# A change to a kernel

A Trainium2 kernel in raw Bass. Each change is traced through the code before it is run; then its result is given, and at the end why.

## The inputs

From the reference program:

~~~python
kernel_name = 'mk_seq_preln_d1_jaxref_r4_9ed6d1'
_drawn_inputs = setup_inputs
def setup_inputs(seed: int=0):
    np.random.seed(seed)
    _w = jnp.asarray
    def _L0_attn_setup():
        import jax, jax.numpy as jnp
        import numpy as np
        DIM = 256
        HEADS = 16
        DIM_HEAD = 64
        DIM_INNER = HEADS * DIM_HEAD
        def rms_norm(x, gamma):
            eps = 1e-12
            norm = jnp.maximum(jnp.linalg.norm(x, axis=-1, keepdims=True), eps)
            return x / norm * x.shape[-1] ** 0.5 * (gamma + 1.0)
        key = jax.random.key(seed)
        k1, k2, k3 = jax.random.split(key, 3)
        x = jax.random.normal(k1, (2, 512, DIM), dtype=jnp.float32)
        gamma = jnp.zeros((DIM,), dtype=jnp.float32)
        w_qkv = jax.random.normal(k2, (DIM, DIM_INNER * 3), dtype=jnp.float32) * DIM ** (-0.5)
        w_out = jax.random.normal(k3, (DIM_INNER, DIM), dtype=jnp.float32) * DIM_INNER ** (-0.5)
        return {'x': x, 'gamma': gamma, 'w_qkv': w_qkv, 'w_out': w_out}
    _L0_attn_in = _L0_attn_setup()
    def _L0_ffn_setup():
        import jax, jax.numpy as jnp
        import numpy as np
        NUM_EXPERTS = 8
        TOP_K = 2
        key = jax.random.key(seed)
        ks = jax.random.split(key, 4)
        B, S, H, F = (4, 1024, 256, 1024)
        x = jax.random.normal(ks[0], (B, S, H), dtype=jnp.float32)
        router_w = jax.random.normal(ks[1], (H, NUM_EXPERTS), dtype=jnp.float32) * 0.02
        w1 = jax.random.normal(ks[2], (H, F), dtype=jnp.float32) * 0.02
        b1 = jnp.zeros((F,), dtype=jnp.float32)
        w2 = jax.random.normal(ks[3], (F, H), dtype=jnp.float32) * 0.02
        b2 = jnp.zeros((H,), dtype=jnp.float32)
        return {'x': x, 'router_w': router_w, 'w1': w1, 'b1': b1, 'w2': w2, 'b2': b2}
    _L0_ffn_in = _L0_ffn_setup()
    _d = {'L0_attn_x': _L0_attn_in['x'], 'L0_attn_gamma': _L0_attn_in['gamma'], 'L0_attn_w_qkv': _L0_attn_in['w_qkv'], 'L0_attn_w_out': _L0_attn_in['w_out'], 'L0_ffn_router_w': _L0_ffn_in['router_w'], 'L0_ffn_w1': _L0_ffn_in['w1'], 'L0_ffn_b1': _L0_ffn_in['b1'], 'L0_ffn_w2': _L0_ffn_in['w2'], 'L0_ffn_b2': _L0_ffn_in['b2']}
    _x0 = _d['L0_attn_x']
    _d['L0_attn_x'] = jax.random.normal(jax.random.fold_in(jax.random.key(seed), 1), (8, 512, 256), dtype=_x0.dtype)
    del _x0
    return _d
def setup_inputs(seed=0):
    import zlib
    import numpy as np
    out = dict(_drawn_inputs(seed))
    spreads = {'L0_attn_gamma': (0.0, 0.416), 'L0_ffn_b1': (0.0, 0.1), 'L0_ffn_b2': (0.0, 0.1)}
    factors = {'L0_ffn_router_w': 8.0}
    for name, (base, spread) in spreads.items():
        noise = np.random.default_rng([zlib.crc32(name.encode()), seed]).standard_normal(out[name].shape)
        drawn = base * np.exp(spread * noise) if base else spread * noise
        out[name] = jnp.asarray(drawn.astype(out[name].dtype))
    for name, factor in factors.items():
        out[name] = (out[name] * factor).astype(out[name].dtype)
    return out
~~~

## The kernel

This version passes the check below. Parts that the changes do not touch are left out, as marked.

~~~python
from contextlib import ExitStack
import concourse.bass as bass
from concourse import mybir
F32 = mybir.dt.float32
F32R = mybir.dt.float32r
ALU = mybir.AluOpType
ACT = mybir.ActivationFunctionType
AX = mybir.AxisListType
P = 128
B, SEQ, D = 8, 512, 256
HEADS, DH = 16, 64
INNER = HEADS * DH
FF = 1024
EXPERTS = 8
TT = SEQ // P
KT = D // P
FT = FF // P
PAIRS = HEADS // 2
NPAIR = B * PAIRS
NHEAD = B * HEADS
NUNIT = 2 * NHEAD
SPB = 2 * HEADS
LN_EPS = 1e-5
RMS_EPS = 1e-12
SCALE = DH ** -0.5
FIRST_SLOT = -15
LAST_SLOT = NUNIT + 3
FFN_LN_SLOT = NUNIT - 5
PS_SCORE = (0, 2)
PS_PT = 4
PS_OUT = 6
PS_AUX = 7
PS_UP = (0, 1)
PS_XT = 2
PS_ROUTER = 4
PS_LAST_OUT = 7
PS_DOWN = (5, 6)
def plan_aux():
    plan, index = {}, {}
    def add(slot, *task):
        index[task] = len(index)
        plan.setdefault(slot, []).append((index[task], *task))
    for slot in range(FIRST_SLOT, LAST_SLOT + 1):
        b, rel = divmod(slot, SPB)
# ... lines 45 to 49 left out
            add(slot, "v", (slot + 3) // 8, rel % 8 - 5)
        if slot in (1, 2):
            add(slot, "v", 0, slot - 1)
        if rel in (25, 26) and b + 1 < B:
            add(slot, "xt", b + 1, rel - 25)
        if rel in (25, 26) and 0 <= b:
            add(slot, "out", 2 * b, rel - 25)
        if rel in (1, 2) and 0 < b:
            add(slot, "out", 2 * b - 2, rel + 1)
        if rel in (9, 10, 17, 18) and 0 < b < B:
# ... lines 60 to 63 left out
def layer_kernel(nc, x, gamma_cols, w_qkv, w_out, router_w, w1, b1_cols, w2, b2_rows, ident, out):
    aux_at, aux_index, last_out = plan_aux()
    x_v = x.rearrange("b (p t) d -> b p t d", t=TT)
    out_v = out.rearrange("b (p t) d -> b p t d", t=TT)
    x1_dram = nc.dram_tensor("x1_scratch", (B, P, TT, D), F32, kind="Internal").ap()
# ... lines 69 to 73 left out
    with ExitStack() as ctx:
        def sb(name, shape, dt, scope=ctx):
            return scope.enter_context(nc.sbuf_tensor(name, shape, dt))
        def sem(name):
            return ctx.enter_context(nc.semaphore(name))
        ps = ctx.enter_context(nc.psum_tensor("ps", [P, 8, 512], F32))
# ... lines 80 to 84 left out
        gain = sb("gain", [P, KT], F32)
        gamma_sb = sb("gamma_sb", [P, KT], F32)
        b1_sb = sb("b1_sb", [P, FT], F32)
# ... lines 88 to 101 left out
        xn = sb("xn", [P, TT, D], F32)
        xT = [sb("xT_hi", [P, KT, SEQ], F32R), sb("xT_lo", [P, KT, SEQ], F32R)]
        QL, QH, KH, KL = range(4)
        nat = sb("nat", [P, 4, SEQ], F32R)
        NPROB = 3
# ... lines 107 to 109 left out
        NSTACK = 3
# ... lines 111 to 115 left out
        NATT = 7
# ... lines 117 to 121 left out
        f_x1 = [xin[:, :, :], prob[:, 0, :].rearrange("p (t d) -> p t d", t=TT), xres[:, :, :]]
        f_x2 = xn
        f_xT = [(xT[0], nat[:, 0:2]), (xT[1], nat[:, 2:4])]
        f_h = [prob[:, 1, 0:SEQ], prob[:, 1, SEQ:2 * SEQ], prob[:, 2, 0:SEQ]]
        f_hT = [p[:, :, :, :].rearrange("p a k q -> p (a k) q") for p in pT]
# ... lines 127 to 152 left out
        s_wlo_pool = sem("weights_lo_pool")
# ... lines 154 to 156 left out
        s_pow = sem("powers_ready")
        s_xn = sem("xn_ready")
        s_score = sem("scores_done")
        s_max = sem("rowmax_done")
        s_exp = sem("exp_done")
# ... lines 162 to 166 left out
        s_pv = sem("pv_done")
# ... lines 168 to 173 left out
        s_aux = sem("aux_block_done")
        s_stack = [sem(f"head_stacked{i}") for i in range(NSTACK)]
        s_x1 = sem("x1_stored")
        s_fx1 = [sem(f"f_x1_loaded{i}") for i in range(3)]
        s_fx2 = sem("f_x2_ready")
        s_fxt = sem("f_x2_transposed")
        s_fxthi = sem("f_xT_hi")
        s_fxtlo = sem("f_xT_lo")
# ... lines 182 to 187 left out
        s_up = sem("up_done")
        s_gelu = sem("gelu_done")
        s_hhi = sem("hidden_hi")
        s_hlo = sem("hidden_lo")
        s_down = sem("down_done")
# ... lines 193 to 196 left out
        EARLY_BANKS = (7, 6, 4, 5, 7)
        def aux_bank(block_no):
            return EARLY_BANKS[block_no] if block_no < len(EARLY_BANKS) else PS_AUX
        N_CONST = 5
        N_CHUNKS = 12
        def weight_chunk(i):
            if i < 6:
                cols, k = i // 2, i % 2
                c = slice(cols * INNER, (cols + 1) * INNER)
                return wqkv_v[:, k, c], [w[:, k, c] for w in wqkv]
            if i < 8:
                c = slice((i - 6) * 4, (i - 6) * 4 + 4)
                return wout_v[:, c, :], [w[:, c, :].rearrange("p k n -> p (k n)") for w in wout]
            if i < 10:
                return w1_v[:, i - 8, :], [w[:, i - 8, :] for w in w1s]
            c = slice((i - 10) * 4, (i - 10) * 4 + 4)
            return w2_v[:, c, :], [w[:, c, :].rearrange("p k n -> p (k n)") for w in w2s]
        stage_of = [0, 1, 2, 3, 0, 1] + [3] * (N_CHUNKS - 6)
        nth_in_stage = [stage_of[:i].count(stage_of[i]) for i in range(N_CHUNKS)]
        POOL_CHUNKS = (2, 3)
        slot_of_chunks = {-8: [0, 1, 2, 3], -3: [4, 5], 12: [6], 18: [7]}
        slot_of_chunks.update({NUNIT - 6 + i: [8 + i] for i in range(4)})
        def weight_stage(i):
            return prob[:, stage_of[i], :] if stage_of[i] < NPROB else wstage[:, :]
        def wait_weight_loaded(eng, i):
            eng.wait_ge(s_wload[stage_of[i]], 16 * (nth_in_stage[i] + 1))
        def wait_weight_split(eng, i):
            if i in POOL_CHUNKS:
                eng.wait_ge(s_wlo_pool, i - POOL_CHUNKS[0] + 1)
            else:
                eng.wait_ge(s_wlo, i + 1 - sum(j < i for j in POOL_CHUNKS))
        def load_weight(sp, i):
            if nth_in_stage[i]:
                wait_weight_split(sp, max(j for j in range(i) if stage_of[j] == stage_of[i]))
            sp.dma_start(weight_stage(i), weight_chunk(i)[0]).then_inc(s_wload[stage_of[i]], 16)
        def weight_slots(slot):
            return slot_of_chunks.get(slot, [])
        def ln_task(slot):
            if slot >= FFN_LN_SLOT:
                return (B, slot - FFN_LN_SLOT) if slot - FFN_LN_SLOT < 6 else None
            b, step = divmod(slot - 17, SPB)
            return (b + 1, step) if step < 7 and 0 <= b + 1 < B else None
        def stack_loads_before(slot_of_stack, head):
            return 48 * (head // NSTACK + 1)
        @block.sync
        def _(sp):
# ... lines 243 to 254 left out
            for slot in range(FIRST_SLOT, LAST_SLOT + 1):
                b, rel = divmod(slot, SPB)
                if rel == 24 and b + 2 < B:
                    sp.wait_ge(s_xn, b + 2)
                    sp.dma_start(xin[:, :, :], x_v[b + 2]).then_inc(s_x, 16)
                if rel == 19 and 1 <= b < B:
                    sp.wait_ge(s_aux, aux_index[("out", 2 * b - 1, TT - 1)] + 1)
                    sp.dma_start(x1_dram[b - 1], xres[:, :, :]).then_inc(s_x1, 16)
                if rel == 20 and 0 <= b < B:
                    if b >= 1:
                        sp.wait_ge(s_x1, 16 * b)
                    sp.dma_start(xres[:, :, :], x_v[b]).then_inc(s_xres, 16)
                pair = (slot + 3) // 4
# ... lines 268 to 276 left out
                        sp.dma_start(dst[0:DH, 0:3, :], src[:, QH:KL + 1, :]).then_inc(s_stack[i], 16)
                        sp.dma_start(dst[DH:P, 0:1, :], src[:, QL:QL + 1, :]).then_inc(s_stack[i], 16)
                        sp.dma_start(dst[DH:P, 1:3, :], src[:, KH:KL + 1, :]).then_inc(s_stack[i], 16)
                if slot == FFN_LN_SLOT:
                    sp.wait_ge(s_xn, B)
                    sp.wait_ge(s_x1, 16)
                    sp.dma_start(f_x1[0], x1_dram[0]).then_inc(s_fx1[0], 16)
                for i in weight_slots(slot - 2):
                    if i + 1 in range(7, N_CHUNKS):
                        load_weight(sp, i + 1)
            def load_x1(c):
                sp.dma_start(f_x1[c % 3], x1_dram[c]).then_inc(s_fx1[c % 3], 16)
            def store_out(c, part):
                sp.wait_ge(s_fo, 2 * c + part + 1)
                sp.dma_start(out_v[c][:, 2 * part:2 * part + 2], f_o[:, c % 2, 2 * part:2 * part + 2])\
                    .then_inc(s_out[c % 2], 16)
            sp.wait_ge(s_pt, NUNIT)
            load_x1(1)
            sp.wait_ge(s_score, NUNIT)
# ... lines 296 to 308 left out
        def _(pe):
            def products(dst, stationary, moving, first, last):
                terms = [(0, 0), (1, 0), (0, 1)]
                for n, (i, j) in enumerate(terms):
                    ins = pe.matmul(dst, stationary[i], moving[j], start=first and n == 0,
                                    stop=last and n == len(terms) - 1)
                return ins
            def scores(n):
                head, half = divmod(n, 2)
                i = head % NSTACK
                if half == 0:
                    pe.wait_ge(s_stack[i], stack_loads_before(i, head))
                if n >= 2:
                    pe.wait_ge(s_exp, n - 1)
                for j in range(2):
                    q0 = (2 * half + j) * P
                    dst = ps[:, PS_SCORE[n % 2] + j, :]
                    pe.matmul(dst, stack[:, i, 0, q0:q0 + P], stack[:, i, 1, :], start=True, stop=False)
                    ins = pe.matmul(dst, stack[:, i, 0, q0:q0 + P], stack[:, i, 2, :], start=False, stop=True)
                ins.then_inc(s_score, 1)
            def transpose_prob(n):
                pe.wait_ge(s_prob, n + 1)
                if n >= 1:
                    pe.wait_ge(s_ptlo, n)
                for j in range(2):
                    for k in range(TT):
                        ins = pe.transpose(ps[:, PS_PT + j, k * P:(k + 1) * P],
                                           prob[:, n % NPROB, j * SEQ + k * P:j * SEQ + (k + 1) * P],
                                           identity[:, :])
                ins.then_inc(s_pt, 1)
            def weighted_values(head, part):
                quad = head // 4
                if part == 0:
                    pe.wait_ge(s_ptlo, 2 * head + 2)
                    pe.wait_ge(s_aux, aux_index[("v", quad, 1)] + 1)
                    if head >= 1:
                        pe.wait_ge(s_head, head)
                for k in range(TT):
                    ins = pe.matmul(ps[:, PS_OUT, :], vbuf[:, quad % 2, k, head % 4, :],
                                    pT[part][:, head % 2, k, :], start=part == 0 and k == 0,
                                    stop=part == 1 and k == TT - 1)
                if part == 1:
                    ins.then_inc(s_pv, 1)
            def aux(block_no, kind, *args):
                done = block_no if block_no >= len(EARLY_BANKS) else min(block_no // 2 * 2, 2)
                if done:
                    pe.wait_ge(s_aux, done)
                bank = ps[:, aux_bank(block_no), :]
                if kind == "xt":
                    b, k = args
                    pe.wait_ge(s_xn, b + 1)
                    if b == 0:
                        pe.wait_ge(s_const, 16 * N_CONST)
                    for t in range(TT):
                        ins = pe.transpose(bank[:, t * P:(t + 1) * P], xn[:, t, k * P:(k + 1) * P],
                                           identity[:, :])
                elif kind in "qk":
                    pair, = args
                    base = (kind == "k") * INNER + pair % PAIRS * P
                    wait_weight_split(pe, 1 if kind == "q" else 3)
                    if kind == "k":
                        pe.wait_ge(s_whi, 4)
                    for k in range(KT):
                        ins = products(bank, [w[:, k, base:base + P] for w in wqkv],
                                       [v[:, k, :] for v in xT], k == 0, k == KT - 1)
                elif kind == "v":
                    quad, part = args
                    base = 2 * INNER + quad % (PAIRS // 2) * 4 * DH
                    wait_weight_split(pe, 5)
                    for t in range(2):
                        c = (2 * part + t) * P
                        for k in range(KT):
                            ins = products(bank[:, t * D:(t + 1) * D], [v[:, k, c:c + P] for v in xT],
                                           [w[:, k, base:base + 4 * DH] for w in wqkv], k == 0, k == KT - 1)
                elif kind == "out":
                    half, tile = args
                    wait_weight_split(pe, 7)
                    pe.wait_ge(s_att, 4 * half + 4)
                    for j in range(4):
                        pair = 4 * half + j
                        ins = products(bank[:, 0:D],
                                       [a[:, pair % NATT, tile * P:(tile + 1) * P] for a in attT],
                                       [w[:, pair % PAIRS, :] for w in wout], j == 0, j == 3)
                ins.then_inc(s_auxfull, 1)
            def transpose_x2(c):
                pe.wait_ge(s_fx2, c + 1)
                if c == 0:
                    pe.wait_ge(s_exp, NUNIT)
                else:
                    pe.wait_ge(s_fxtlo, c)
                for k in range(KT):
                    for t in range(TT):
                        ins = pe.transpose(ps[:, PS_XT + k, t * P:(t + 1) * P],
                                           f_x2[:, t, k * P:(k + 1) * P], identity[:, :])
                ins.then_inc(s_fxt, 1)
            def route(c):
                pe.wait_ge(s_fxtlo, c + 1)
                if c >= 1:
                    pe.wait_ge(s_frs, c)
                for k in range(KT):
                    for part in range(2):
                        ins = pe.matmul(ps[0:2 * EXPERTS, PS_ROUTER, :], rw_parts[:, k, :],
                                        f_xT[part][c % 2][:, k, :], start=k == 0 and part == 0,
                                        stop=k == KT - 1 and part == 1)
                ins.then_inc(s_frm, 1)
            def transpose_logits(c):
                pe.wait_ge(s_flt, c + 1)
                for t in range(TT):
                    ins = pe.transpose(ps[:, PS_ROUTER, t * 2 * EXPERTS:(t + 1) * 2 * EXPERTS],
                                       r_logitT[:, t * P:(t + 1) * P], identity[0:2 * EXPERTS, 0:2 * EXPERTS])
                ins.then_inc(s_frt, 1)
            def up(c, f):
                n = c * FT + f
                if n >= 2:
                    pe.wait_ge(s_gelu, n - 1)
                for k in range(KT):
                    ins = products(ps[:, PS_UP[n % 2], :], [w[:, k, f * P:(f + 1) * P] for w in w1s],
                                   [v[c % 2][:, k, :] for v in f_xT], k == 0, k == KT - 1)
                ins.then_inc(s_up, 1)
            def down(c, tile):
                part, t = divmod(tile, 2)
                if c >= 1 and t == 0:
                    pe.wait_ge(s_fy, 2 * (c - 1) + part + 1)
                for f in range(FT):
                    if tile == 0:
                        pe.wait_ge(s_hlo, c * FT + f + 1)
                    ins = products(ps[:, PS_DOWN[part], t * D:(t + 1) * D],
                                   [h[:, f, tile * P:(tile + 1) * P] for h in f_hT],
                                   [w[:, f, :] for w in w2s], f == 0, f == FT - 1)
                if t == 1:
                    ins.then_inc(s_down, 1)
            for slot in range(FIRST_SLOT, LAST_SLOT + 1):
                if 0 <= slot < NUNIT:
                    scores(slot)
                for block_of_aux in aux_at.get(slot, []):
                    aux(*block_of_aux)
                if 0 <= slot - 2 < NUNIT:
                    transpose_prob(slot - 2)
                if slot == NUNIT + 1:
                    transpose_x2(0)
                if 0 <= (slot - 4) // 2 < NHEAD:
                    weighted_values(*divmod(slot - 4, 2))
            route(0)
            wait_weight_split(pe, N_CHUNKS - 1)
            for c in range(B):
                for f in range(FT):
                    up(c, f)
                    if c == 0 and f == 0:
                        transpose_logits(0)
                if c == 0:
                    for block_of_out in last_out:
                        aux(*block_of_out)
                if c + 1 < B:
                    transpose_x2(c + 1)
                down(c, 0)
                down(c, 1)
# ... lines 465 to 471 left out
        def _(act):
            def aux_hi(block_no, kind, *args):
                act.wait_ge(s_auxfull, block_no + 1)
                bank = ps[:, aux_bank(block_no), :]
                if kind == "xt":
                    ins = act.activation(xT[0][:, args[1], :], bank, ACT.Copy, scale=gain[:, args[1]:args[1] + 1])
                elif kind == "q":
                    pair, = args
                    for head in (2 * pair - 2, 2 * pair - 1):
                        if head >= 0:
                            act.wait_ge(s_stack[head % NSTACK], stack_loads_before(head % NSTACK, head))
                    ins = act.activation(nat[:, QH, :], bank, ACT.Copy, scale=SCALE)
                elif kind == "k":
# ... lines 485 to 488 left out
                                         bank.rearrange("p (t h d) -> p t h d", t=2, h=4), ACT.Copy)
                ins.then_inc(s_auxhi, 1)
            def x2_hi(c):
                act.wait_ge(s_fxt, c + 1)
                act.activation(f_xT[0][c % 2][:, :, :], ps[:, PS_XT:PS_XT + 2, :], ACT.Copy).then_inc(s_fxthi, 1)
            for slot in range(FIRST_SLOT, LAST_SLOT + 1):
                if slot == NUNIT + 2:
                    x2_hi(0)
                for i in weight_slots(slot):
                    wait_weight_loaded(act, i)
                    act.activation(weight_chunk(i)[1][0], weight_stage(i), ACT.Copy).then_inc(s_whi, 1)
                for block_of_aux in aux_at.get(slot, []):
                    if block_of_aux[1] != "out":
# ... lines 502 to 515 left out
                if 0 <= n < NUNIT:
                    act.wait_ge(s_max, n + 1)
                    if n >= NPROB:
                        act.wait_ge(s_pt, n - NPROB + 1)
                    for j in range(2):
                        ins = act.activation(prob[:, n % NPROB, j * SEQ:(j + 1) * SEQ],
                                             ps[:, PS_SCORE[n % 2] + j, :], ACT.Exp,
                                             bias=negmax[:, n % 4, j:j + 1], accum_out=rowsum[:, n % 4, j:j + 1])
                    ins.then_inc(s_exp, 1)
            def copy_logits(c):
                act.wait_ge(s_frm, c + 1)
                act.activation(r_logitT[:, :], ps[0:2 * EXPERTS, PS_ROUTER, :], ACT.Copy).then_inc(s_flt, 1)
            def router_exp(c):
                act.wait_ge(s_frs, c + 1)
                act.activation(r_exp[:, :, :], r_shift[:, :, :], ACT.Exp).then_inc(s_fre, 1)
            copy_logits(0)
            for c in range(B):
                for f in range(FT):
                    n = c * FT + f
                    act.wait_ge(s_up, n + 1)
                    if n >= 3:
                        act.wait_ge(s_hlo, n - 2)
                    act.activation(f_h[n % 3], ps[:, PS_UP[n % 2], :], ACT.Gelu_apprx_tanh,
                                   bias=b1_sb[:, f:f + 1]).then_inc(s_gelu, 1)
                if c == 0:
                    router_exp(0)
                if c + 1 < B:
# ... lines 543 to 546 left out
        def _(pool):
            pool.memset(half_pos[:, :], 0.5).then_inc(s_half, 1)
            pool.memset(half_neg[:, :], -0.5).then_inc(s_half, 1)
            pool.wait_ge(s_half, 2)
            def powers(n):
                pool.wait_ge(s_var, n + 1)
                pool.tensor_tensor(ln_std[:, :], ln_mv[:, :, 1], half_pos[:, :], ALU.pow)
                pool.tensor_tensor(ln_rstd[:, :], ln_veps[:, :], half_neg[:, :], ALU.pow).then_inc(s_pow, 1)
            def times(dst, src, scalar):
                return pool.tensor_scalar(dst, src, scalar, 1.0, ALU.mult, ALU.mult)
            for slot in range(FIRST_SLOT, LAST_SLOT + 2):
                n = slot - 1
                if 0 <= n < NUNIT:
                    pool.wait_ge(s_inv, n + 1)
                    for j in range(2):
                        p = prob[:, n % NPROB, j * SEQ:(j + 1) * SEQ]
# ... lines 563 to 567 left out
                for i in weight_slots(slot):
                    if i in POOL_CHUNKS:
                        pool.wait_ge(s_whi, i + 1)
                        hi_part, lo_part = weight_chunk(i)[1]
                        pool.tensor_tensor(lo_part, weight_stage(i), hi_part, ALU.subtract).then_inc(s_wlo_pool, 1)
                pair, r = divmod(slot - 8, 4)
                if r == 0 and 0 <= pair < NPAIR:
                    pool.wait_ge(s_head, 2 * pair + 2)
                    if pair >= NATT:
                        pool.wait_ge(s_aux, aux_index[("out", (pair - NATT) // 4, TT - 1)] + 1)
                    pool.tensor_scalar(attT[0][:, pair % NATT, :], att32[:, :], 1.0, 1.0, ALU.mult, ALU.mult)\
                        .then_inc(s_atthi, 1)
                    pool.wait_ge(s_atthi, pair + 1)
                    pool.tensor_tensor(attT[1][:, pair % NATT, :], att32[:, :], attT[0][:, pair % NATT, :],
                                       ALU.subtract).then_inc(s_att, 1)
            for c in range(B):
                for f in range(FT):
                    n = c * FT + f
                    pool.wait_ge(s_gelu, n + 1)
                    if c >= 1 and f == 0:
                        pool.wait_ge(s_down, 2 * c)
                    pool.tensor_scalar(f_hT[0][:, f, :], f_h[n % 3], 1.0, 1.0, ALU.mult, ALU.mult)\
                        .then_inc(s_hhi, 1)
                    if c == 0 and f == 4:
                        powers(B + 1)
                if c + 2 < B:
                    powers(B + c + 2)
        @block.vector
        def _(dve):
            chain = [0]
            def link(ins):
                chain[0] += 1
                ins.then_inc(s_dve, 1)
                dve.wait_ge(s_dve, chain[0])
            def statistics_step(src, t, last):
                link(dve.bn_stats(ln_stats[:, t, :], src))
                link(dve.bn_aggr(ln_mv[:, t, :], ln_stats[:, t, :]))
                if last:
                    dve.tensor_scalar(ln_veps[:, :], ln_mv[:, :, 1], LN_EPS, None, ALU.add).then_inc(s_var, 1)
            def attention_scale():
                root = float(D) ** 0.5
                link(dve.scalar_tensor_tensor(ln_norm[:, 0, :], ln_std[:, :], root, ln_rstd[:, :],
                                              ALU.mult, ALU.mult))
                link(dve.tensor_scalar(ln_norm[:, 1, :], ln_norm[:, 0, :], RMS_EPS, None, ALU.max))
                link(dve.reciprocal(ln_norm[:, 2, :], ln_norm[:, 1, :]))
                link(dve.scalar_tensor_tensor(ln_scale[:, :], ln_rstd[:, :], root, ln_norm[:, 2, :],
                                              ALU.mult, ALU.mult))
            def normalise(dst, src, t, scale):
                return dve.tensor_scalar(dst, src, ln_mv[:, t, 0:1], scale[:, t:t + 1], ALU.subtract, ALU.mult)
            def lo(dst, full, hi, scale=None):
                if scale is None:
                    return dve.tensor_tensor(dst, full, hi, ALU.subtract)
                return dve.scalar_tensor_tensor(dst, full, scale, hi, ALU.mult, ALU.subtract)
            def aux_done(block_no, kind, *args):
                bank = ps[:, aux_bank(block_no), :]
                if kind == "out":
                    half, tile = args
                    dve.wait_ge(s_auxfull, block_no + 1)
                    if half % 2 == 0:
                        dve.wait_ge(s_xres, 16 * (half // 2 + 1))
                    else:
                        dve.wait_ge(s_aux, aux_index[("out", half - 1, tile)] + 1)
                    dve.tensor_tensor(xres[:, tile, :], bank[:, 0:D], xres[:, tile, :], ALU.add)\
                        .then_inc(s_aux, 1)
                    return
                hi_no = sum(1 for k in range(block_no + 1) if aux_kind[k] != "out")
                dve.wait_ge(s_auxhi, hi_no)
                if kind == "xt":
                    k = args[1]
                    ins = lo(xT[1][:, k, :], bank, xT[0][:, k, :], gain[:, k:k + 1])
                elif kind == "q":
                    ins = lo(nat[:, QL, :], bank, nat[:, QH, :], SCALE)
                elif kind == "k":
                    ins = lo(nat[:, KL, :], bank, nat[:, KH, :])
                else:
                    quad, part = args
                    v = vbuf[:, quad % 2, 2 * part:2 * part + 2, :, :]
                    ins = lo(v[:, :, :, DH:2 * DH], bank.rearrange("p (t h d) -> p t h d", t=2, h=4),
                             v[:, :, :, 0:DH])
                ins.then_inc(s_aux, 1)
            aux_kind = [task[0] for task in aux_index]
            def ffn_stats(c, t):
                if t == 0:
                    dve.wait_ge(s_fx1[c % 3], 16 * (c // 3 + 1))
                statistics_step(f_x1[c % 3][:, t, :], t, t == TT - 1)
            def ffn_normalise(c):
                dve.wait_ge(s_pow, B + c + 1)
                if c >= 1:
                    dve.wait_ge(s_fxt, c)
                for t in range(TT):
                    ins = normalise(f_x2[:, t, :], f_x1[c % 3][:, t, :], t, ln_rstd)
                ins.then_inc(s_fx2, 1)
            def ffn_split(c):
                dve.wait_ge(s_fxthi, c + 1)
                lo(f_xT[1][c % 2][:, :, :], ps[:, PS_XT:PS_XT + 2, :], f_xT[0][c % 2][:, :, :]).then_inc(s_fxtlo, 1)
            for slot in range(FIRST_SLOT, LAST_SLOT + 1):
                n = slot
                if 0 <= n < NUNIT:
                    dve.wait_ge(s_score, n + 1)
# ... lines 667 to 669 left out
                if 0 <= n < NUNIT:
                    dve.wait_ge(s_exp, n + 1)
                    dve.reciprocal(rowinv[:, n % 4, :], rowsum[:, n % 4, :]).then_inc(s_inv, 1)
                for block_of_aux in aux_at.get(slot, []):
                    aux_done(*block_of_aux)
                n = slot - 2
                if 0 <= n < NUNIT:
# ... lines 677 to 679 left out
                        "p k (j q) -> p j k q", j=2) for p in pT]
                    lo(part[1], ps[:, PS_PT:PS_PT + 2, :].rearrange("p j (k q) -> p j k q", k=TT),
                       part[0]).then_inc(s_ptlo, 1)
                if slot == NUNIT + 2:
                    ffn_split(0)
                head, part = divmod(slot - 4, 2)
                if part == 1 and 0 <= head < NHEAD:
                    dve.wait_ge(s_vlo, head + 1)
                    if head >= 2 and head % 2 == 0:
                        dve.wait_ge(s_att, head // 2)
                    dve.tensor_tensor(att32[head % 2 * DH:(head % 2 + 1) * DH, :], ps[0:DH, PS_OUT, :],
                                      vlo_part[:, :], ALU.add).then_inc(s_head, 1)
                if slot == -9:
                    dve.wait_ge(s_const, 16 * N_CONST)
                    dve.tensor_scalar(gain[:, :], gamma_sb[:, :], 1.0, None, ALU.add)
                    link(dve.tensor_copy(rw_parts[:, :, 0:EXPERTS], rw_sb[:, :, :]))
# ... lines 696 to 703 left out
                if task:
# ... lines 705 to 714 left out
                    elif step == 5:
                        dve.wait_ge(s_pow, b + 1)
                        attention_scale()
                    elif step == 6:
                        for t in range(TT):
                            ins = normalise(xn[:, t, :], xb[:, t, :], t, ln_scale)
                        ins.then_inc(s_xn, 1)
            def routing_shift(c):
                dve.wait_ge(s_frt, c + 1)
                logits = ps[:, PS_ROUTER, 0:TT * 2 * EXPERTS].rearrange("p (t e) -> p t e", t=TT)
                link(dve.tensor_copy(r_half[:, :, :], logits[:, :, EXPERTS:]))
                link(dve.tensor_tensor(r_logit[:, :, :], logits[:, :, 0:EXPERTS], r_half[:, :, :], ALU.add))
                link(dve.tensor_reduce(r_max[:, :], r_logit[:, :, :], AX.X, ALU.max))
                dve.tensor_tensor(r_shift[:, :, :], r_logit[:, :, :],
                                  r_max[:, :].unsqueeze(2).broadcast_to((P, TT, EXPERTS)),
                                  ALU.subtract).then_inc(s_frs, 1)
# ... lines 731 to 758 left out
                                                   f_x1[c % 3][:, tile, :], ALU.mult, ALU.add)
                ins.then_inc(s_fo, 1)
            for c in range(B):
                for f in range(FT):
                    n = c * FT + f
                    dve.wait_ge(s_hhi, n + 1)
                    lo(f_hT[1][:, f, :], f_h[n % 3], f_hT[0][:, f, :]).then_inc(s_hlo, 1)
                    if c == 0 and f == 0:
                        routing_shift(0)
                    if c == 0 and 1 <= f <= TT:
                        ffn_stats(1, f - 1)
                    if c == 0 and f == 6:
                        ffn_normalise(1)
                if c == 0:
                    for block_of_out in last_out:
                        aux_done(*block_of_out)
# ... lines 775 to 786 left out
def kernel(**inputs):
# ... lines 788 to 790 left out
    get = lambda name: np.asarray(inputs[name])
# ... lines 792 to 805 left out
    args = [nc.dram_tensor(k, v.shape, mybir.dt.from_np(v.dtype), kind="ExternalInput").ap()
            for k, v in arrays.items()]
    out = nc.dram_tensor("out_y", (B, SEQ, D), F32, kind="ExternalOutput").ap()
# ... lines 809 to 812 left out
~~~

## The check

Each version is built for the chip and then run in the instruction-level simulator with its race detector on. The run must end, and the outputs must be finite and agree with the reference within bounds. A version can fail by a data race, a semaphore race, a deadlock, NaN or inf, wrong values, a read of memory that it has not written, or a refusal by the build. The simulator fills memory that was never written with NaN and refuses most reads of bytes that still belong to an earlier tile.

## Change 1, to the kernel above

~~~diff
--- before.py
+++ after.py
@@ -25,7 +25,8 @@
 SCALE = DH ** -0.5
 FIRST_SLOT = -15
 LAST_SLOT = NUNIT + 3
-FFN_LN_SLOT = NUNIT - 5
+UP_SLOT = NUNIT
+TAIL_UPS = 4
 PS_SCORE = (0, 2)
 PS_PT = 4
 PS_OUT = 6
@@ -50,7 +51,7 @@
             add(slot, "v", (slot + 3) // 8, rel % 8 - 5)
         if slot in (1, 2):
             add(slot, "v", 0, slot - 1)
-        if rel in (25, 26) and b + 1 < B:
+        if rel in (25, 26) and 0 <= b + 1 <= B:
             add(slot, "xt", b + 1, rel - 25)
         if rel in (25, 26) and 0 <= b:
             add(slot, "out", 2 * b, rel - 25)
@@ -213,16 +214,17 @@
             return w2_v[:, c, :], [w[:, c, :].rearrange("p k n -> p (k n)") for w in w2s]
         stage_of = [0, 1, 2, 3, 0, 1] + [3] * (N_CHUNKS - 6)
         nth_in_stage = [stage_of[:i].count(stage_of[i]) for i in range(N_CHUNKS)]
-        POOL_CHUNKS = (2, 3)
+        POOL_CHUNKS = (2, 3, 8, 9, 10, 11)
         slot_of_chunks = {-8: [0, 1, 2, 3], -3: [4, 5], 12: [6], 18: [7]}
-        slot_of_chunks.update({NUNIT - 6 + i: [8 + i] for i in range(4)})
+        slot_of_chunks.update({NUNIT - 7: [8], NUNIT - 6: [9], NUNIT - 4: [10], NUNIT - 2: [11]})
+        HIDDEN_SLOTS = [UP_SLOT + 2, UP_SLOT + 3]
         def weight_stage(i):
             return prob[:, stage_of[i], :] if stage_of[i] < NPROB else wstage[:, :]
         def wait_weight_loaded(eng, i):
             eng.wait_ge(s_wload[stage_of[i]], 16 * (nth_in_stage[i] + 1))
         def wait_weight_split(eng, i):
             if i in POOL_CHUNKS:
-                eng.wait_ge(s_wlo_pool, i - POOL_CHUNKS[0] + 1)
+                eng.wait_ge(s_wlo_pool, POOL_CHUNKS.index(i) + 1)
             else:
                 eng.wait_ge(s_wlo, i + 1 - sum(j < i for j in POOL_CHUNKS))
         def load_weight(sp, i):
@@ -232,10 +234,12 @@
         def weight_slots(slot):
             return slot_of_chunks.get(slot, [])
         def ln_task(slot):
-            if slot >= FFN_LN_SLOT:
-                return (B, slot - FFN_LN_SLOT) if slot - FFN_LN_SLOT < 6 else None
             b, step = divmod(slot - 17, SPB)
-            return (b + 1, step) if step < 7 and 0 <= b + 1 < B else None
+            return (b + 1, step) if step < 7 and 0 <= b + 1 <= B else None
+        def aux_of(slot):
+            blocks = aux_at.get(slot, [])
+            cut = len(blocks) if slot < 0 else 1
+            return blocks[:cut], blocks[cut:]
         def stack_loads_before(slot_of_stack, head):
             return 48 * (head // NSTACK + 1)
         @block.sync
@@ -257,6 +261,10 @@
                 if rel == 24 and b + 2 < B:
                     sp.wait_ge(s_xn, b + 2)
                     sp.dma_start(xin[:, :, :], x_v[b + 2]).then_inc(s_x, 16)
+                if rel == 24 and b + 2 == B:
+                    sp.wait_ge(s_xn, B)
+                    sp.wait_ge(s_x1, 16)
+                    sp.dma_start(f_x1[0], x1_dram[0]).then_inc(s_fx1[0], 16)
                 if rel == 19 and 1 <= b < B:
                     sp.wait_ge(s_aux, aux_index[("out", 2 * b - 1, TT - 1)] + 1)
                     sp.dma_start(x1_dram[b - 1], xres[:, :, :]).then_inc(s_x1, 16)
@@ -277,12 +285,8 @@
                         sp.dma_start(dst[0:DH, 0:3, :], src[:, QH:KL + 1, :]).then_inc(s_stack[i], 16)
                         sp.dma_start(dst[DH:P, 0:1, :], src[:, QL:QL + 1, :]).then_inc(s_stack[i], 16)
                         sp.dma_start(dst[DH:P, 1:3, :], src[:, KH:KL + 1, :]).then_inc(s_stack[i], 16)
-                if slot == FFN_LN_SLOT:
-                    sp.wait_ge(s_xn, B)
-                    sp.wait_ge(s_x1, 16)
-                    sp.dma_start(f_x1[0], x1_dram[0]).then_inc(s_fx1[0], 16)
-                for i in weight_slots(slot - 2):
-                    if i + 1 in range(7, N_CHUNKS):
+                for i in weight_slots(slot - 1):
+                    if 6 < i + 1 < N_CHUNKS:
                         load_weight(sp, i + 1)
             def load_x1(c):
                 sp.dma_start(f_x1[c % 3], x1_dram[c]).then_inc(s_fx1[c % 3], 16)
@@ -356,7 +360,10 @@
                 bank = ps[:, aux_bank(block_no), :]
                 if kind == "xt":
                     b, k = args
-                    pe.wait_ge(s_xn, b + 1)
+                    if b < B:
+                        pe.wait_ge(s_xn, b + 1)
+                    else:
+                        pe.wait_ge(s_fx2, 1)
                     if b == 0:
                         pe.wait_ge(s_const, 16 * N_CONST)
                     for t in range(TT):
@@ -390,19 +397,22 @@
                                        [a[:, pair % NATT, tile * P:(tile + 1) * P] for a in attT],
                                        [w[:, pair % PAIRS, :] for w in wout], j == 0, j == 3)
                 ins.then_inc(s_auxfull, 1)
+            def wait_x2_split(c):
+                if c == 0:
+                    pe.wait_ge(s_aux, aux_index[("xt", B, KT - 1)] + 1)
+                else:
+                    pe.wait_ge(s_fxtlo, c)
             def transpose_x2(c):
                 pe.wait_ge(s_fx2, c + 1)
-                if c == 0:
-                    pe.wait_ge(s_exp, NUNIT)
-                else:
-                    pe.wait_ge(s_fxtlo, c)
+                if c >= 2:
+                    pe.wait_ge(s_fxtlo, c - 1)
                 for k in range(KT):
                     for t in range(TT):
                         ins = pe.transpose(ps[:, PS_XT + k, t * P:(t + 1) * P],
                                            f_x2[:, t, k * P:(k + 1) * P], identity[:, :])
                 ins.then_inc(s_fxt, 1)
             def route(c):
-                pe.wait_ge(s_fxtlo, c + 1)
+                wait_x2_split(c)
                 if c >= 1:
                     pe.wait_ge(s_frs, c)
                 for k in range(KT):
@@ -419,6 +429,10 @@
                 ins.then_inc(s_frt, 1)
             def up(c, f):
                 n = c * FT + f
+                if n == 0:
+                    wait_x2_split(0)
+                    wait_weight_split(pe, 9)
+                    pe.wait_ge(s_exp, NUNIT)
                 if n >= 2:
                     pe.wait_ge(s_gelu, n - 1)
                 for k in range(KT):
@@ -440,24 +454,27 @@
             for slot in range(FIRST_SLOT, LAST_SLOT + 1):
                 if 0 <= slot < NUNIT:
                     scores(slot)
-                for block_of_aux in aux_at.get(slot, []):
+                early, late = aux_of(slot)
+                for block_of_aux in early:
                     aux(*block_of_aux)
                 if 0 <= slot - 2 < NUNIT:
                     transpose_prob(slot - 2)
-                if slot == NUNIT + 1:
-                    transpose_x2(0)
                 if 0 <= (slot - 4) // 2 < NHEAD:
                     weighted_values(*divmod(slot - 4, 2))
+                for block_of_aux in late:
+                    aux(*block_of_aux)
+                if 0 <= slot - UP_SLOT < TAIL_UPS:
+                    up(0, slot - UP_SLOT)
             route(0)
-            wait_weight_split(pe, N_CHUNKS - 1)
             for c in range(B):
-                for f in range(FT):
+                for f in range(TAIL_UPS if c == 0 else 0, FT):
                     up(c, f)
-                    if c == 0 and f == 0:
+                    if c == 0 and f == TAIL_UPS:
                         transpose_logits(0)
                 if c == 0:
                     for block_of_out in last_out:
                         aux(*block_of_out)
+                    wait_weight_split(pe, N_CHUNKS - 1)
                 if c + 1 < B:
                     transpose_x2(c + 1)
                 down(c, 0)
@@ -474,7 +491,9 @@
                 act.wait_ge(s_auxfull, block_no + 1)
                 bank = ps[:, aux_bank(block_no), :]
                 if kind == "xt":
-                    ins = act.activation(xT[0][:, args[1], :], bank, ACT.Copy, scale=gain[:, args[1]:args[1] + 1])
+                    b, k = args
+                    scale = gain[:, k:k + 1] if b < B else 1.0
+                    ins = act.activation(xT[0][:, k, :], bank, ACT.Copy, scale=scale)
                 elif kind == "q":
                     pair, = args
                     for head in (2 * pair - 2, 2 * pair - 1):
@@ -489,11 +508,15 @@
                                          bank.rearrange("p (t h d) -> p t h d", t=2, h=4), ACT.Copy)
                 ins.then_inc(s_auxhi, 1)
             def x2_hi(c):
-                act.wait_ge(s_fxt, c + 1)
+                act.wait_ge(s_fxt, c)
                 act.activation(f_xT[0][c % 2][:, :, :], ps[:, PS_XT:PS_XT + 2, :], ACT.Copy).then_inc(s_fxthi, 1)
+            def gelu(n):
+                act.wait_ge(s_up, n + 1)
+                if n >= 3:
+                    act.wait_ge(s_hlo, n - 2)
+                act.activation(f_h[n % 3], ps[:, PS_UP[n % 2], :], ACT.Gelu_apprx_tanh,
+                               bias=b1_sb[:, n % FT:n % FT + 1]).then_inc(s_gelu, 1)
             for slot in range(FIRST_SLOT, LAST_SLOT + 1):
-                if slot == NUNIT + 2:
-                    x2_hi(0)
                 for i in weight_slots(slot):
                     wait_weight_loaded(act, i)
                     act.activation(weight_chunk(i)[1][0], weight_stage(i), ACT.Copy).then_inc(s_whi, 1)
@@ -522,6 +545,8 @@
                                              ps[:, PS_SCORE[n % 2] + j, :], ACT.Exp,
                                              bias=negmax[:, n % 4, j:j + 1], accum_out=rowsum[:, n % 4, j:j + 1])
                     ins.then_inc(s_exp, 1)
+                if 0 <= slot - UP_SLOT < TAIL_UPS:
+                    gelu(slot - UP_SLOT)
             def copy_logits(c):
                 act.wait_ge(s_frm, c + 1)
                 act.activation(r_logitT[:, :], ps[0:2 * EXPERTS, PS_ROUTER, :], ACT.Copy).then_inc(s_flt, 1)
@@ -530,13 +555,8 @@
                 act.activation(r_exp[:, :, :], r_shift[:, :, :], ACT.Exp).then_inc(s_fre, 1)
             copy_logits(0)
             for c in range(B):
-                for f in range(FT):
-                    n = c * FT + f
-                    act.wait_ge(s_up, n + 1)
-                    if n >= 3:
-                        act.wait_ge(s_hlo, n - 2)
-                    act.activation(f_h[n % 3], ps[:, PS_UP[n % 2], :], ACT.Gelu_apprx_tanh,
-                                   bias=b1_sb[:, f:f + 1]).then_inc(s_gelu, 1)
+                for f in range(TAIL_UPS if c == 0 else 0, FT):
+                    gelu(c * FT + f)
                 if c == 0:
                     router_exp(0)
                 if c + 1 < B:
@@ -554,6 +574,15 @@
                 pool.tensor_tensor(ln_rstd[:, :], ln_veps[:, :], half_neg[:, :], ALU.pow).then_inc(s_pow, 1)
             def times(dst, src, scalar):
                 return pool.tensor_scalar(dst, src, scalar, 1.0, ALU.mult, ALU.mult)
+            def hidden_hi(n):
+                c, f = divmod(n, FT)
+                pool.wait_ge(s_gelu, n + 1)
+                if c == 0 and f in (0, TT):
+                    pool.wait_ge(s_pv, NHEAD - 1 + f // TT)
+                if c >= 1 and f == 0:
+                    pool.wait_ge(s_down, 2 * c)
+                pool.tensor_scalar(f_hT[0][:, f, :], f_h[n % 3], 1.0, 1.0, ALU.mult, ALU.mult)\
+                    .then_inc(s_hhi, 1)
             for slot in range(FIRST_SLOT, LAST_SLOT + 2):
                 n = slot - 1
                 if 0 <= n < NUNIT:
@@ -570,6 +599,8 @@
                         pool.wait_ge(s_whi, i + 1)
                         hi_part, lo_part = weight_chunk(i)[1]
                         pool.tensor_tensor(lo_part, weight_stage(i), hi_part, ALU.subtract).then_inc(s_wlo_pool, 1)
+                if slot in HIDDEN_SLOTS:
+                    hidden_hi(HIDDEN_SLOTS.index(slot))
                 pair, r = divmod(slot - 8, 4)
                 if r == 0 and 0 <= pair < NPAIR:
                     pool.wait_ge(s_head, 2 * pair + 2)
@@ -581,14 +612,9 @@
                     pool.tensor_tensor(attT[1][:, pair % NATT, :], att32[:, :], attT[0][:, pair % NATT, :],
                                        ALU.subtract).then_inc(s_att, 1)
             for c in range(B):
-                for f in range(FT):
-                    n = c * FT + f
-                    pool.wait_ge(s_gelu, n + 1)
-                    if c >= 1 and f == 0:
-                        pool.wait_ge(s_down, 2 * c)
-                    pool.tensor_scalar(f_hT[0][:, f, :], f_h[n % 3], 1.0, 1.0, ALU.mult, ALU.mult)\
-                        .then_inc(s_hhi, 1)
-                    if c == 0 and f == 4:
+                for f in range(len(HIDDEN_SLOTS) if c == 0 else 0, FT):
+                    hidden_hi(c * FT + f)
+                    if c == 0 and f == FT - 2:
                         powers(B + 1)
                 if c + 2 < B:
                     powers(B + c + 2)
@@ -634,7 +660,8 @@
                 dve.wait_ge(s_auxhi, hi_no)
                 if kind == "xt":
                     k = args[1]
-                    ins = lo(xT[1][:, k, :], bank, xT[0][:, k, :], gain[:, k:k + 1])
+                    scale = gain[:, k:k + 1] if args[0] < B else None
+                    ins = lo(xT[1][:, k, :], bank, xT[0][:, k, :], scale)
                 elif kind == "q":
                     ins = lo(nat[:, QL, :], bank, nat[:, QH, :], SCALE)
                 elif kind == "k":
@@ -652,14 +679,17 @@
                 statistics_step(f_x1[c % 3][:, t, :], t, t == TT - 1)
             def ffn_normalise(c):
                 dve.wait_ge(s_pow, B + c + 1)
-                if c >= 1:
-                    dve.wait_ge(s_fxt, c)
+                if c >= 2:
+                    dve.wait_ge(s_fxt, c - 1)
                 for t in range(TT):
                     ins = normalise(f_x2[:, t, :], f_x1[c % 3][:, t, :], t, ln_rstd)
                 ins.then_inc(s_fx2, 1)
             def ffn_split(c):
-                dve.wait_ge(s_fxthi, c + 1)
+                dve.wait_ge(s_fxthi, c)
                 lo(f_xT[1][c % 2][:, :, :], ps[:, PS_XT:PS_XT + 2, :], f_xT[0][c % 2][:, :, :]).then_inc(s_fxtlo, 1)
+            def hidden_lo(n):
+                dve.wait_ge(s_hhi, n + 1)
+                lo(f_hT[1][:, n % FT, :], f_h[n % 3], f_hT[0][:, n % FT, :]).then_inc(s_hlo, 1)
             for slot in range(FIRST_SLOT, LAST_SLOT + 1):
                 n = slot
                 if 0 <= n < NUNIT:
@@ -670,7 +700,8 @@
                 if 0 <= n < NUNIT:
                     dve.wait_ge(s_exp, n + 1)
                     dve.reciprocal(rowinv[:, n % 4, :], rowsum[:, n % 4, :]).then_inc(s_inv, 1)
-                for block_of_aux in aux_at.get(slot, []):
+                early, late = aux_of(slot)
+                for block_of_aux in early:
                     aux_done(*block_of_aux)
                 n = slot - 2
                 if 0 <= n < NUNIT:
@@ -680,8 +711,6 @@
                         "p k (j q) -> p j k q", j=2) for p in pT]
                     lo(part[1], ps[:, PS_PT:PS_PT + 2, :].rearrange("p j (k q) -> p j k q", k=TT),
                        part[0]).then_inc(s_ptlo, 1)
-                if slot == NUNIT + 2:
-                    ffn_split(0)
                 head, part = divmod(slot - 4, 2)
                 if part == 1 and 0 <= head < NHEAD:
                     dve.wait_ge(s_vlo, head + 1)
@@ -689,6 +718,10 @@
                         dve.wait_ge(s_att, head // 2)
                     dve.tensor_tensor(att32[head % 2 * DH:(head % 2 + 1) * DH, :], ps[0:DH, PS_OUT, :],
                                       vlo_part[:, :], ALU.add).then_inc(s_head, 1)
+                for block_of_aux in late:
+                    aux_done(*block_of_aux)
+                if slot in HIDDEN_SLOTS:
+                    hidden_lo(HIDDEN_SLOTS.index(slot))
                 if slot == -9:
                     dve.wait_ge(s_const, 16 * N_CONST)
                     dve.tensor_scalar(gain[:, :], gamma_sb[:, :], 1.0, None, ALU.add)
@@ -715,7 +748,7 @@
                     elif step == 5:
                         dve.wait_ge(s_pow, b + 1)
                         attention_scale()
-                    elif step == 6:
+                    elif step == 6 and b < B:
                         for t in range(TT):
                             ins = normalise(xn[:, t, :], xb[:, t, :], t, ln_scale)
                         ins.then_inc(s_xn, 1)
@@ -759,16 +792,15 @@
                                                    f_x1[c % 3][:, tile, :], ALU.mult, ALU.add)
                 ins.then_inc(s_fo, 1)
             for c in range(B):
-                for f in range(FT):
-                    n = c * FT + f
-                    dve.wait_ge(s_hhi, n + 1)
-                    lo(f_hT[1][:, f, :], f_h[n % 3], f_hT[0][:, f, :]).then_inc(s_hlo, 1)
-                    if c == 0 and f == 0:
+                first = len(HIDDEN_SLOTS) if c == 0 else 0
+                for f in range(first, FT):
+                    hidden_lo(c * FT + f)
+                    if c == 0 and f - first < TT:
+                        ffn_stats(1, f - first)
+                    if c == 0 and f == first + 1:
                         routing_shift(0)
-                    if c == 0 and 1 <= f <= TT:
-                        ffn_stats(1, f - 1)
-                    if c == 0 and f == 6:
-                        ffn_normalise(1)
+                if c == 0:
+                    ffn_normalise(1)
                 if c == 0:
                     for block_of_out in last_out:
                         aux_done(*block_of_out)
~~~

### Trace

1. Hunks in order.
- Constants: `FFN_LN_SLOT` (251) goes; `UP_SLOT` = 256 and `TAIL_UPS` = 4 arrive.
- `plan_aux`: an `xt` for b = 8 at slots 249 and 250 (bank 7).
- Weights: chunks 8–11 move to Pool, at slots 249, 250, 252, 254. Counter is `POOL_CHUNKS.index(i) + 1`.
- `ln_task(B)` at slots 241–247; `aux_of` splits a slot's blocks.
- SP: `f_x1[0]` loads at slot 216; weight loads follow one slot later instead of two.
- PE: `xt` waits `s_fx2`; `wait_x2_split`; `transpose_x2` from c = 1; four `up` calls in slots 256–259.
- ACT: `xt` scale 1.0 for b = 8, `x2_hi` count, `gelu(n)` in slots 256–259.
- Pool: `hidden_hi(0)`, `(1)` at slots 258, 259; `powers(B + 1)` after f = 6.
- DVE: `hidden_lo`, late blocks, shifted counts, statistics interleaving.

2. Does the early load of `f_x1[0]` (xin) overwrite live data? b = 6, rel = 24 is slot 216. `s_xn` ≥ 8 follows the normalise of batch 7 at slot 215, the last printed use of xin. `s_x1` ≥ 16 could be ambiguous among several stores, but each `xres` load waits `16 * b`, so at slot 216 the count is already 96. Closed.

3. Is xn free when `ffn_normalise(0)` rewrites it near slot 246? Its last readers are the `xt` transposes of batch 7 at 217 and 218. DVE itself passed `s_auxhi` for those blocks before finishing them. The statistics branch for b = B is in omitted lines; `step == 6 and b < B` keeps the ordinary normalise off it. `s_fx2` becomes 1, which PE awaits before `xt(8, ·)`.

4. Does `xt(8, ·)` clobber xT under Q, K or V products? The printed `v` form gives quad 31 at slots 245 and 246. The q/k slots are omitted; SP's pair index `(slot + 3) // 4` is 63 at 249. In any case ACT writes xT after `s_auxfull` of a later block, and PE matmuls complete in issue order, as the Trainium skill's TensorE page states. DVE writes the low half after `s_auxhi`. Later q/k blocks would read wrong data, but every earlier batch boundary uses this same rel 25/26 position, and batch 8 has no q/k work. Destination agrees: `f_xT[0][0]` is xT hi and `f_xT[1][0]` is xT lo. The 1.0 scale and the subtract with `scale` None match, with one PSUM operand.

5. Can the early/late split deadlock? At slot 249 the order is `xt` early, `out(14, 0)` late. PE's late block waits `s_aux` = its block number, satisfied by DVE's early finish. Before it PE needs `s_prob` 248 and `s_ptlo` from slot 248, products of earlier slots. DVE takes the same early, lo, head, late order, so `s_aux` keeps block order. `out` has no `aux_hi`, so ACT waits on no late block here. Slots 257 and 258 hold a single `out(14, 2)` and `out(14, 3)`, early.

6. Weight chain: load 8 at slot 19 waits `s_wlo` = 8 − 2 = 6 (chunks 0, 1, 4, 5, 6, 7), correct. Chunk 8: ACT at 249, Pool waits `s_whi` 9 and makes `s_wlo_pool` 3. SP at 250 loads chunk 9 after that; ACT at 250 waits for it; Pool gives 4. Chunk 10 loads at 251 and is split at 252 (5); chunk 11 loads at 253 and is split at 254 (6). Pool at 249 first needs unit 248, already fed by earlier ACT work. No cycle appears. Pool also waits for ACT's read, so reuse of `wstage` is ordered. Where w1 and w2 live is omitted; chunk 8 moves one slot earlier and stays after every ACT wait of slot 248.

7. Is bank 0 free for `up(0, 0)` at slot 256? Units 254 and 255 held banks 0–1 and 2–3. `s_exp` ≥ 256 covers ACT, and each exp waits `s_max`, covering DVE. The xT data arrives by `s_aux`, the weights by `s_wlo_pool` 4. `up(0, 2)` waits `s_gelu` 1, `up(0, 3)` waits 2.

8. Does `gelu` overwrite a live probability tile? `f_h[0..1]` is prob[1], last unit 253; `f_h[2]` is prob[2], last unit 254. PE transposes 253 at slot 255 and 254 at slot 256, both before `up(0, 0)`. `gelu(0)` waits `s_up` 1. prob[0], unit 255, is not in f_h.

9. Does `hidden_hi` overwrite pT early? f = 0–3 is a = 0, head 126; `s_pv` 127 marks that head's part 1 done. f = 4 waits 128 for head 127. DVE's low writes follow `s_hhi`. Both halves are covered.

10. Tail progress. ACT's `gelu(3)` at slot 259 needs `s_hlo` 1 from DVE slot 258, which needs Pool slot 258: `s_gelu` 1 and `s_pv` 127 (PE slot 257). No link returns to `gelu(3)`. Pool's slot 260 needs `s_head` 128 and `out(14, 3)`, both produced by DVE by slot 259. `gelu(4)` needs `s_hlo` 2 from slot 259; `gelu(5)` needs the loop's f = 2.

11. The removed `s_fxtlo` wait before `route(0)` used to guard bank 4. PE already waited `s_ptlo` 256 for head 127 at slot 258, so DVE has read that bank and ACT's high half precedes it. Closed by `pe.wait_ge(s_ptlo, 2 * head + 2)`. The removed `s_exp` wait in `transpose_x2` (banks 2–3) is covered by that of `up(0, 0)`.

12. Counts for c ≥ 1: `transpose_x2(1)` makes `s_fxt` 1, `x2_hi(1)` waits 1, `ffn_split(1)` waits `s_fxthi` 1 and makes `s_fxtlo` 1. `transpose_x2(2)` waits 1; `ffn_normalise(2)` waits `s_fxt` 1. At c = 7 the waits are 7, 7 and 6 in the same pattern. `ffn_normalise(1)` loses a wait, but DVE finished `xt(8, 1)` earlier.

13. DVE at c = 0: f = 2–5 run statistics 0–3, giving `s_var` 10. `powers(9)` waits 10 after Pool's f = 6, whose `gelu(6)` needs `s_hlo` 4 from DVE f = 3. `routing_shift` at f = 3 needs PE's `up(0, 4)` with `s_gelu` 3, and `copy_logits` after `gelu(3)`; neither needs DVE f = 3. `down` then finds `s_wlo_pool` 6; bank 5 is closed by step 11, bank 6 by `s_hlo` 8, which follows DVE's last head addition.

14. Forecast: no fault is met in the printed lines. The riskiest new access is the hidden write into pT while head 127 is unfinished; `pool.wait_ge(s_pv, NHEAD - 1 + f // TT)` closes it. Residual doubt lies in the omitted placement of w1/w2 and the omitted b = B branch. A pass is expected.

Verdict before the run: it passes the check (chance of passing: 82 in 100).

### Result

The version passed the check.

## Why change 1 passed

A near version failed with a data race:

~~~text
RaceCondition: Single-core race (core 0)
WRITE(xn) without proper synchronization with prior op WRITE(xn) which is DVE instruction #1276, but this WRITE is only synchronized with DVE instructions through #1275.
Prior Instruction I-17146 : DVE TensorScalarPtr wait:S[powers_ready]>=9 out=[dt.float32@xn_set:[[1024, 128], [1, 256]]] in=[dt.float32@xin_set:[[1024, 128], [1, 256]], dt.float32@ln_mv_set:[[8, 128], [1, 1]], dt.float32@ln_rstd_set:[[4, 128], [1, 1]]] op0=AluOpType.subtract reverse0=False op1=AluOpType.mult reverse1=False apply_transpose=False is_tensor_scalar_addr=False is_scalar_tensor_tensor=False is_tensor_tensor_scan=False negate_second_output=False 
[cut]
~~~

From that version to this one:

~~~diff
--- before.py
+++ after.py
@@ -749,5 +749,5 @@
                         dve.wait_ge(s_pow, b + 1)
                         attention_scale()
-                    elif step == 6:
+                    elif step == 6 and b < B:
                         for t in range(TT):
                             ins = normalise(xn[:, t, :], xb[:, t, :], t, ln_scale)
~~~

The easiest place to break was `xn` at the end of attention. `ln_task` now admits b = B, so its seven steps run at slots 241 to 247. `f_x2 = xn`, and `ffn_normalise(0)` must be the only writer before `xt(8, 0)` and `xt(8, 1)` transpose it. The branch that calls `ffn_normalise(0)` is left out, near step 5 by the trace's reading.

`elif step == 6 and b < B:` keeps step 6, slot 247, from normalising into `xn` again. The near version had plain `elif step == 6:`. Its message gives the prior write as a DVE op on `xn` that waits `powers_ready` >= 9 and reads `ln_rstd`. That matches `ffn_normalise(0)`: `dve.wait_ge(s_pow, B + c + 1)` is 9, and the ordinary normalise uses `ln_scale`. The second write is cut from the message; as the two versions differ only in that guard, it is step 6's `normalise(xn[:, t, :], xb[:, t, :], t, ln_scale)`, issued with no wait on #1276.

The deciding rule comes from the message: a later DVE write must be synchronised with the earlier one, and program order was not accepted. By the code, `pe.wait_ge(s_fx2, 1)` would not cover the second write either, so PE could read `xn` scaled by `ln_scale`; that consequence was not run.

The trace in hindsight. Step 3 decided the case: it names `step == 6 and b < B` as what keeps the ordinary normalise off `xn` after `ffn_normalise(0)`. It said that the b = B branch is left out, so the call site stayed unseen; the message confirms a write with `powers_ready` >= 9 and `ln_rstd`. Step 14 chose the hidden write into pT as the riskiest access, while the near run broke at the guard.

Steps 4, 6 and 14 rested on left-out lines: the q/k slots, the place of w1 and w2, and the b = B branch. The pass shows that none of these fails in the simulator; it settles nothing about the chip.

To carry over. When a stepped schedule is widened to one extra batch that shares a buffer under another name (`f_x2 = xn`), check for every step which writes still run for that batch, and whether a semaphore separates two writes on one engine.
